# A change to a kernel

A Trainium2 kernel in raw Bass. Each change is traced through the code before it is run; then its result is given, and at the end why.

## The inputs

From the reference program:

~~~python
kernel_name = 'mk_prb_d1_jaxref_r4_40b166'
_drawn_inputs = setup_inputs
def setup_inputs(seed: int=0):
    np.random.seed(seed)
    _w = jnp.asarray
    def _L0_attn_setup():
        import jax, jax.numpy as jnp
        import numpy as np
        import math
        FACTOR = 1
        key = jax.random.key(seed)
        x = jax.random.normal(key, (8, 128, 1024), dtype=jnp.float32)
        return {'x': x}
    _L0_attn_in = _L0_attn_setup()
    def _L0_ffn_setup():
        import jax, jax.numpy as jnp
        import numpy as np
        _TRIPLES = [(1, 2, 3), (1, 4, 5), (1, 7, 6), (2, 4, 6), (2, 5, 7), (3, 4, 7), (3, 6, 5)]
        def _oct_struct():
            S = np.zeros((8, 8, 8), np.float32)
            S[0, 0, 0] = 1.0
            for i in range(1, 8):
                S[0, i, i] = 1.0
                S[i, 0, i] = 1.0
                S[i, i, 0] = -1.0
            for a, b, c in _TRIPLES:
                for x, y, z in ((a, b, c), (b, c, a), (c, a, b)):
                    S[x, y, z] = 1.0
                    S[y, x, z] = -1.0
            return jnp.asarray(S)
        S_OCT = _oct_struct()
        N_EMBD = 1024
        HIDDEN = 2732
        def ternary_dequant(W):
            scale = jnp.mean(jnp.abs(W))
            Wq = scale * jnp.clip(jnp.round(W / scale), -1.0, 1.0)
            return W + jax.lax.stop_gradient(Wq - W)
        def oct_ternary_linear(xp, W):
            Wq = ternary_dequant(W)
            M = jnp.einsum('jik,jod->koid', S_OCT, Wq)
            return jnp.einsum('...id,koid->...ko', xp, M)
        key = jax.random.key(seed)
        k1, k2, k3, k4 = jax.random.split(key, 4)
        B, T = (2, 512)
        d8, h8 = (N_EMBD // 8, HIDDEN // 8)
        std_in = 1.0 / np.sqrt(N_EMBD)
        std_h = 1.0 / np.sqrt(HIDDEN)
        return {'x': jax.random.normal(k1, (B, T, N_EMBD), jnp.float32), 'w_gate': jax.random.normal(k2, (8, h8, d8), jnp.float32) * std_in, 'w_up': jax.random.normal(k3, (8, h8, d8), jnp.float32) * std_in, 'w_down': jax.random.normal(k4, (8, d8, h8), jnp.float32) * std_h}
    _L0_ffn_in = _L0_ffn_setup()
    _d = {'L0_attn_x': _L0_attn_in['x'], 'L0_ffn_w_gate': _L0_ffn_in['w_gate'], 'L0_ffn_w_up': _L0_ffn_in['w_up'], 'L0_ffn_w_down': _L0_ffn_in['w_down']}
    _x0 = _d['L0_attn_x']
    _d['L0_attn_x'] = jax.random.normal(jax.random.fold_in(jax.random.key(seed), 1), (1, 2048, 1024), dtype=_x0.dtype)
    del _x0
    return _d
def setup_inputs(seed=0):
    import zlib
    import numpy as np
    out = dict(_drawn_inputs(seed))
    spreads = {}
    factors = {}
    for name, (base, spread) in spreads.items():
        noise = np.random.default_rng([zlib.crc32(name.encode()), seed]).standard_normal(out[name].shape)
        drawn = base * np.exp(spread * noise) if base else spread * noise
        out[name] = jnp.asarray(drawn.astype(out[name].dtype))
    for name, factor in factors.items():
        out[name] = (out[name] * factor).astype(out[name].dtype)
    return out
~~~

## The kernel

This version passes the check below. Parts that the changes do not touch are left out, as marked.

~~~python
def octonion_ffn_attention_kernel(nc, x, w_gate, w_up, w_down, dft, lag, out):
    import concourse.bass as bass
    from concourse import mybir
    from contextlib import ExitStack
    F32, F16, I32 = mybir.dt.float32, mybir.dt.float16, mybir.dt.int32
    ALU, ACT, AX = mybir.AluOpType, mybir.ActivationFunctionType, mybir.AxisListType
    P = 128
    ROWS, D = x.shape
    NJ, HB, DB = w_gate.shape
    NC = 3
    CH = -(-HB // NC)
    WIDE = tuple(len(range(c, HB, NC)) for c in range(NC))
    T = 256
    NT = T // P
    G = ROWS // T
    NTILE = ROWS // P
    N_W = NJ * HB * DB
    EPS = 1e-5
    XS = 512.0
    HS = 2.0 ** -7
    POWER = 1.0 / 4096.0
    MARGIN = 112.0
    LAG_SCALE = 16.0
    NL = lag.shape[2]
    NQ = dft.shape[1]
    TOP = 6
    STEPS = 35
    FEW = 64
    UP_SPECTRAL = (((0, 0, 10), (0, 11, 12), (1, 1, 13), (1, 10, 11), (2, 4, 8), (2, 15, 14), (3, 5, 15), (3, 14, 9)),
                   ((0, 6, 12), (0, 7, 8), (1, 12, 13), (1, 13, 9), (2, 2, 14), (2, 3, 10), (3, 8, 15), (3, 9, 11)))
    UP_TERMS = (((0, 18, 1), (0, 19, 5), (1, 20, 3), (1, 23, 6), (2, 16, 2), (2, 21, 4), (3, 17, 7), (3, 22, 0)),
                ((0, 19, 1), (0, 20, 6), (1, 18, 4), (1, 23, 2), (2, 21, 0), (2, 22, 5), (3, 16, 7), (3, 17, 3)))
    DOWN_SPECTRAL = (((0, 2, 9), (0, 9, 13), (1, 3, 12), (1, 8, 8), (2, 6, 11), (2, 13, 15), (3, 7, 14), (3, 12, 10)),
                     ((0, 0, 15), (0, 11, 8), (1, 1, 9), (1, 10, 14), (2, 4, 13), (2, 15, 10), (3, 5, 11), (3, 14, 12)))
    DOWN_TERMS = (((0, 20, 2), (0, 23, 7), (1, 16, 1), (1, 17, 5), (2, 18, 3), (2, 21, 4), (3, 19, 6), (3, 22, 0)),
                  ((0, 21, 2), (0, 24, 4), (1, 19, 0), (1, 20, 7), (2, 22, 5), (2, 23, 1), (3, 18, 6), (3, 25, 3)))
    UP_EIGHTS = ((16, 0, 1, 1), (17, 1, 3, -1), (20, 4, 2, 1), (22, 6, 2, -1))
    DOWN_EIGHTS = ((16, 0, 4, 1), (20, 4, 2, -1), (22, 6, 2, 1), (24, 0, 2, -1))
    NS, NSD = 24, 26
    DIRECTS = 2
# ... lines 41 to 46 left out
    DIRECT = [[(k // 2, j, 4 * (i % 2) + i // 2, -sign if k == 6 else sign) for (j, i), (k, sign) in product.items() if k % 2 == Y] for Y in range(2)]
# ... lines 48 to 52 left out
    OPEN = len(opening)
    units = [u for u, _ in opening]
# ... lines 55 to 67 left out
    N = len(units)
# ... lines 69 to 72 left out
    place = {u: n for n, u in enumerate(units)}
    bank = [b for _, b in opening] + [(n - OPEN + 3) % 4 for n in range(OPEN, N)]
    owner = {u: ([units[i] for i in range(n - 1, -1, -1) if bank[i] == bank[n] and units[i][0] != "-"] + [None])[0] for n, u in enumerate(units)}
    def is_direct(u):
        return u[0] in "GU" and u[1] == 0 and u[2] < DIRECTS
    def rank(kinds, direct=(False, True)):
        return {u: i for i, u in enumerate(u for u in units if u[0] in kinds and is_direct(u) in direct)}
# ... lines 80 to 85 left out
    g_no, u_no, n_no = rank("G"), rank("U"), rank("N")
    LAST = len(u_no) - 1
# ... lines 88 to 91 left out
            two = sorted(spare[:2])
            spare = spare[2:]
            halves[u[1:3]] = tuple(i for i, _ in two)
            free_after[u[1:3]] = [n for _, n in two if n]
        if u[0] == "N":
            spare += [(halves[u[1], c][u[2]], u) for c in range(NC) if (u[1], c) in halves]
    sum_at, var_at, rstd_at, norm_at, dot_at = {}, {}, {}, {}, {}
    for g in range(2, G):
        a, b = g - 2, g - 1
        if g == 2:
            rstd_at[u_no["U", 0, 1, 0]] = g
        else:
            sum_at[place["G", b, 0, 0]] = g
            var_at[place["U", b, 0, 0]], var_at[place["G", b, 0, 1]] = (g, 0), (g, 1)
            rstd_at[u_no["U", b, 0, 0]] = g
        norm_at[place["N", b - 1, 0]] = g
        dot_at[place["N", b - 1, 1]] = g
    rstd_at[0] = 1
    silu_at, product_at = {}, {}
    lags_at = {place[u] + 2: u for u in f_no if u[1] == 1}
    x_sums = {place[u] + 1: u for u in x_no if u[1] > 1}
# ... lines 113 to 133 left out
    with ctx:
        def sb(name, shape, dt):
            return ctx.enter_context(nc.sbuf_tensor(name, shape, dt))
        def sem(name):
            return ctx.enter_context(nc.semaphore(name))
        wg = sb("wg", [P, NC, NS, P], F16)
        wu = sb("wu", [P, NC, NS, P], F16)
# ... lines 141 to 159 left out
        asum = sums[:, :].rearrange("p (m i) -> p m i", i=4)
        tot, thr = few[:, 6:9], few[:, 9:12]
        gsc, ngsc, hsc, nhsc, osc, nosc, fs = [few[:, i:i + 1] for i in range(12, 19)]
        gsc4, ngsc4, hsc4, nhsc4 = [few[:, i:i + 1] for i in range(19, 23)]
        sm = sb("sm", [P, NTILE], F32)
        nm = sb("nm", [P, NTILE], F32)
        vr = sb("vr", [P, NTILE], F32)
        r0 = sb("r0", [P, NT], F32)
        rr = sb("rr", [P, NT], F32)
        rs = sb("rs", [P, NTILE], F32)
        nmrs = sb("nmrs", [P, NTILE], F32)
        onep = sb("onep", [P, NTILE], F32)
        mh = sb("mh", [P, NT], F32)
        dmin = sb("dmin", [P, NTILE], F32)
        dots = sb("dots", [P, NTILE], F32)
# ... lines 175 to 198 left out
        acc = ctx.enter_context(nc.psum_tensor("acc", [P, 4, 2, 512], F32))
        def bank_pair(n, rows=P):
            return acc[0:rows, bank[n], :, :]
# ... lines 202 to 208 left out
        x_mm = sem("x_mm"); spec_mm = sem("spec_mm"); term_mm = sem("term_mm"); part_mm = sem("part_mm"); part_out = sem("part_out"); dft_mm = sem("dft_mm"); lag_mm = sem("lag_mm"); flag_mm = sem("flag_mm")
        copied = sem("copied"); l1_done = sem("l1_done"); y_done = sem("y_done")
        xhi_done = sem("xhi_done"); neg_done = sem("neg_done"); xhs_done = sem("xhs_done"); xlo_done = sem("xlo_done"); x_ready = sem("x_ready"); fold_done = sem("fold_done")
        silu_done = sem("silu_done"); h_done = sem("h_done"); hhi_done = sem("hhi_done"); h_free = sem("h_free")
        hpair_done = sem("hpair_done"); hs_done = sem("hs_done"); hhs_done = sem("hhs_done"); h_ready = sem("h_ready")
        sum_done = sem("sum_done"); mean_done = sem("mean_done"); few_sum = sem("few_sum"); squared = sem("squared"); shift_done = sem("shift_done"); first_mean = sem("first_mean"); var_done = sem("var_done");
        newton = sem("newton"); ln_done = sem("ln_done"); onep_done = sem("onep_done"); norm_done = sem("norm_done"); dot_done = sem("dot_done")
        power_done = sem("power_done"); bound_done = sem("bound_done"); z_done = sem("z_done"); tail_mult = sem("tail_mult"); tail_high = sem("tail_high"); tail_odd = sem("tail_odd"); tail_pair = sem("tail_pair"); tail_sum = sem("tail_sum"); tail_ready = sem("tail_ready"); out_done = sem("out_done")
        chain = sem("chain"); flag_sum = sem("flag_sum"); flag_done = sem("flag_done"); dve_tick = sem("dve_tick")
        s_sem = {n: sem("slow_" + n) for n in ("x_in", "ex_in", "dve", "act", "st", "ob")}
        s_lag = sem("slow_lag"); s_add = sem("slow_add")
        x_rows = x.rearrange("(n p) d -> n p d", p=P)
        out_rows = out.rearrange("(n p) d -> n p d", p=P)
        block = ctx.enter_context(nc.Block())
        def operand(g, c, t, form, level):
            rows = slice(0, WIDE[c])
            if (g, c) == (G - 1, NC - 1):
                return xop[rows, G % 2, form, level, P * t:P * (t + 1)]
            return hop[rows, halves[g, c][t], form, level, :]
        def last_operands(t, first, level):
            return xop[0:CH, G % 2, first:first + 4, level, P * t:P * (t + 1)]
        def half_of(g, c, first, level):
            if (g, c) == (G - 1, NC - 1):
                return by_tile(xop[0:CH, G % 2, first:first + 4, level, :])
            a, b = halves[g, c]
            return hop[0:CH, a:b + 1:b - a, first:first + 4, level, :]
        def by_tile(a):
            return a.rearrange("p i (b t) -> p b i t", t=P)
# ... lines 237 to 240 left out
        def _(sp):
            def last_rows(m, w):
                sp.dma_start(stage[m][112:113, :].rearrange("p (j e) -> p j e", j=NJ),
                             w[:, NC * 112:NC * 113, :].rearrange("j (p c) d -> p j (c d)", c=NC)).then_inc(w_in[m], 16)
                sp.dma_start(stage[m][113:114, :].rearrange("p (j e) -> p j e", j=NJ)[:, :, 0:2 * DB],
                             w[:, NC * 113:HB, :].rearrange("j (p c) d -> p j (c d)", c=2)).then_inc(w_in[m], 16)
# ... lines 247 to 260 left out
            def load_x(g):
                sp.wait_ge(x_mm, x_no["X", g - 1, 1] + 1)
                sp.wait_ge(dot_done, NT * g)
                for t in range(NT):
                    sp.dma_start(xr[:, t, :], x_rows[NT * g + t, :, :]).then_inc(x_in[t], 16)
# ... lines 266 to 309 left out
            def take_banks(u):
                if owner[u]:
                    bank_free(owner[u])
            def sums_ready(u):
                t = ("T", "GU".index(u[0]), u[2])
                if t == ("T", 0, 0):
                    pe.wait_ge(first_slots, 1)
                else:
                    pe.wait_ge(slots_done, slots_no[t] + 1)
            def eights_ready(u):
                pe.wait_ge(eights_done, eights_no["T", "GU".index(u[0]), u[2]] + 1)
# ... lines 321 to 362 left out
            def idle_work(k):
                for _ in range(k):
                    nc.tensor.transpose(acc[:, 3, 1, 0:P], ident[:, :], ident[:, :])
            def x_unit(u):
                take_banks(u)
                pe.wait_ge(norm_done, NT * u[1] + NT)
                for i in range(4):
                    for t in range(NT):
                        j = 2 * i + u[2]
                        last = nc.tensor.transpose(acc[:, bank[place[u]], i // 2, T * (i % 2) + P * t:T * (i % 2) + P * (t + 1)],
                                                   xr[:, t, DB * j:DB * (j + 1)], ident[:, :])
                last.then_inc(x_mm, 1)
            def spectrum(u):
                take_banks(u)
                if u[1] == 0:
                    pe.wait_ge(tab_in, 32)
                pe.wait_ge(fold_done, u[1] + 1)
                pe.wait_ge(xhs_done, x_no["X", u[1], 0] + 1)
                for m in range(NQ):
                    for q in range(NQ):
                        fold = xop[:, u[1] % 2, 9, 0, :] if q == 0 else fold1[:, :]
                        last = nc.tensor.matmul(acc[:, bank[place[u]], 0, T * m:T * (m + 1)], dft_sb[:, q, P * m:P * (m + 1)], fold,
                                                start=m == 0 and q == 0, stop=m == NQ - 1 and q == NQ - 1)
                last.then_inc(dft_mm, 1)
            def lags(u):
                pe.wait_ge(power_done, f_no[u] + 1)
                for t in range(NT):
                    for m in range(NQ):
                        last = nc.tensor.matmul(acc[:, bank[place[u]], 1, NL * t:NL * (t + 1)], pw[:, m, P * t:P * (t + 1)], lag_sb[:, m, :],
                                                start=t == 0 and m == 0, stop=t == NT - 1 and m == NQ - 1)
                last.then_inc(lag_mm, 1)
# ... lines 394 to 410 left out
            def total(m, u):
                pe.wait_ge(abs_done[m], 4 if m == 0 else 1)
                nc.tensor.matmul(acc[:, bank[place[u]], 0, P - 4:P], ones[:, :], asum[:, m, :], start=True, stop=True).then_inc(total_mm, 1)
# ... lines 414 to 478 left out
            def second_half(v, banks=(0, 1)):
                if v[0] in "GU":
                    if v[3] == 0 and v[1:3] in ((0, 2), (1, 0), (1, 1)):
                        eights_ready(v)
                    pe.wait_ge(y_done, 4 * quad_no[v] + 4)
                    gate_up(place[v], v, 1)
                elif v[0] == "N":
                    pe.wait_ge(y_done, 4 * quad_no[v] + 4)
                    down(place[v], v, 1, banks=banks)
# ... lines 488 to 538 left out
        def _(act):
# ... lines 540 to 542 left out
            def dump(g):
                return pk[:, :, :, :].rearrange("p a i t -> p (a i t)") if g == 2 else junk[:, :]
            def row_sum(g, t):
                k = NT * g + t
                act.wait_ge(x_in[t], 16 * (g + 1))
                act.wait_ge(sum_done, k - 1)
                act.wait_ge(var_done, NT * g)
                if g == 2:
                    act.wait_ge(l1_done, 16)
                nc.scalar.activation(dump(g), xr[:, t, :], ACT.Copy, accum_out=sm[:, k:k + 1]).then_inc(sum_done, 1)
                if t == NT - 1:
                    act.wait_ge(sum_done, k)
                    nc.scalar.activation(nm[:, NT * g:NT * g + NT], sm[:, NT * g:NT * g + NT], ACT.Copy, scale=-1.0 / D).then_inc(mean_done, 1)
            def row_var(g, t):
                k = NT * g + t
                act.wait_ge(mean_done, g)
                act.wait_ge(sum_done, NT * g + 1)
                act.wait_ge(var_done, k)
                nc.scalar.activation(dump(g), xr[:, t, :], ACT.Square, bias=nm[:, k:k + 1], accum_out=vr[:, k:k + 1]).then_inc(var_done, 1)
            def normalise(g, t):
                k = NT * g + t
                act.wait_ge(ln_done, g + 1)
                nc.scalar.activation(xr[:, t, :], xr[:, t, :], ACT.Identity, bias=nmrs[:, k:k + 1], scale=rs[:, k:k + 1]).then_inc(norm_done, 1)
            def absolute_gate(half):
                act.wait_ge(zeroed, 1)
                if half == 0:
                    act.wait_ge(w_in[0], 48)
                else:
                    act.wait_ge(gate_rest, 16)
                quarter = NJ * NC * DB // 4
                cols = slice((2 * half + 1) * quarter, (2 * half + 2) * quarter)
                nc.scalar.activation(abs_junk[0:CH, cols], stage[0][0:CH, cols], ACT.Abs, accum_out=asum[0:CH, 0, 2 + half:3 + half]).then_inc(abs_done[0], 1)
            def absolute(m):
                act.wait_ge(w_in[m], 48 if m < 2 else 16)
                act.wait_ge(zeroed, 1)
                whole = NJ * NC * DB
                if m == 1:
                    act.wait_ge(abs_done[0], 4)
                    nc.scalar.activation(abs_junk[0:CH, 0:whole], stage[1][0:CH, :], ACT.Abs, accum_out=asum[0:CH, 1, 0:1]).then_inc(abs_done[1], 1)
                else:
                    act.wait_ge(abs_done[1], 1)
                    nc.scalar.activation(abs_junk[:, 0:NJ * HB], stage[2], ACT.Abs, accum_out=asum[:, 2, 0:1]).then_inc(abs_done[2], 1)
            def signs(u):
                _, m, c = u
# ... lines 587 to 597 left out
                for b in range(2):
                    nc.scalar.activation(wt[k % 2][0:rows, 4 * b:4 * b + 4, 0:cols],
                                         acc[0:rows, bank[n], b, :].rearrange("p (j d) -> p j d", j=4)[:, :, 0:cols],
                                         ACT.Sign, bias=thr[0:rows, m:m + 1]).then_inc(sign_done, 1)
            def negate(u):
                _, m, c = u
                act.wait_ge(tern_done, 2 * t_no[u] + 2)
                if u == ("T", 1, 1):
                    act.wait_ge(var_done, 2 * NT)
                nc.scalar.activation(negated[m, c][:, :, 0:WIDE[c]], (wg, wu)[m][:, c, 2 * NJ:3 * NJ, 0:WIDE[c]], ACT.Copy, scale=-1.0).then_inc(neg_done, 1)
            def eights(u):
                _, m, c = u
# ... lines 610 to 626 left out
            def odd_two(u):
                q = quad_no[u]
                rows = CH if u[0] in "GU" else P
                pair = bank_pair(place[u], rows)
                if q >= 2:
                    act.wait_ge(l1_done, 4 * q - 4)
                if u == ("G", 0, 2, 0):
                    act.wait_ge(var_done, 3 * NT)
                if u[0] == "X":
                    act.wait_ge(x_mm, x_no[u] + 1)
                    if u[1] == 0:
                        act.wait_ge(xlo_done, x_no[u] + 1)
                else:
                    act.wait_ge(spec_mm, sums_no[u] + 1)
                nc.scalar.activation(pk[0:rows, q % 2, :, :], pair[:, :, T:2 * T], ACT.Copy, scale=XS if u[0] == "X" else 1.0).then_inc(copied, 1)
            def x_high(u):
                act.wait_ge(x_mm, x_no[u] + 1)
                nc.scalar.activation(xop[:, u[1] % 2, 4 * u[2]:4 * u[2] + 4, 0, :], bank_pair(place[u]).rearrange("p b (i t) -> p (b i) t", t=T),
                                     ACT.Copy, scale=XS).then_inc(xhi_done, 1)
            def x_sums_high(u):
                act.wait_ge(y_done, 4 * quad_no[u] + 4)
                nc.scalar.activation(xop[:, u[1] % 2, NJ + 4 * u[2]:NJ + 4 * u[2] + 4, 0, :],
                                     bank_pair(place[u]).rearrange("p b (i t) -> p (b i) t", t=T), ACT.Copy).then_inc(xhs_done, 1)
            def power(u):
                act.wait_ge(dft_mm, f_no[u] + 1)
                nc.scalar.activation(pw[:, :, :].rearrange("p m t -> p (m t)"), acc[:, bank[place[u]], 0, :], ACT.Square, scale=POWER).then_inc(power_done, 1)
# ... lines 653 to 666 left out
            def h_high(u):
                _, g, c, Y = u
                m = u_no[u]
                h = hx[0:CH, m % 4, :, :]
                if m == 0:
                    act.wait_ge(abs_done[2], 1)
                if m < LAST:
                    act.wait_ge(h_done, m + 1)
                else:
                    act.wait_ge(tail_pair, 2)
                    h = last_h
                for v in free_after[g, c]:
                    act.wait_ge(term_mm, prod_no[v] + 1)
                nc.scalar.activation(half_of(g, c, 4 * Y, 0), by_tile(h), ACT.Copy).then_inc(hhi_done, 1)
            def h_sums_high(u):
                _, g, c, Y = u
                m = u_no[u]
                if m < LAST:
                    act.wait_ge(hs_done, 2 * m + 2)
                    sums = hs[:, 0:4, :]
                else:
                    act.wait_ge(tail_sum, 2)
                    sums = last_sums
                nc.scalar.activation(half_of(g, c, NJ + 4 * Y, 0), by_tile(sums), ACT.Copy).then_inc(hhs_done if m < LAST else tail_high, 1)
            for t in range(NT):
                act.wait_ge(few_sum, t + 1)
                if t:
                    act.wait_ge(squared, t)
                nc.scalar.activation(junk[:, :].bitcast(mybir.dt.bfloat16), xr[:, t, :], ACT.Square, bias=nmrs[:, t:t + 1], scale=-float(FEW), accum_out=vr[:, t:t + 1]).then_inc(squared, 1)
            absolute_gate(0)
            normalise(0, 0)
# ... lines 698 to 753 left out
            for n in range(OPEN, N + 8):
                if n in norm_at:
                    normalise(norm_at[n], 0)
                    normalise(norm_at[n], 1)
                if n in z_at:
                    g, t = z_at[n]
                    k = NT * g + t
                    act.wait_ge(zx_in[t], 16 * (g + 1))
                    act.wait_ge(onep_done, g + 1)
                    nc.scalar.activation(zx[:, t, :], zx[:, t, :], ACT.Identity, bias=nmrs[:, k:k + 1], scale=onep[:, k:k + 1]).then_inc(z_done, 1)
                early = n < N and inner.get(units[n]) in ("first", "up", "ahead")
                if early and inner[units[n]] == "ahead":
                    odd_two(units[n])
                if n in round_at:
                    h_sums_high(round_at[n])
                if early and inner[units[n]] != "ahead":
                    odd_two(units[n])
                if n in high_at:
                    h_high(high_at[n])
                if 2 <= n < N and units[n - 2] == ("U", G - 1, NC - 1, 1):
                    for b in range(2):
                        act.wait_ge(tail_mult, b + 1)
                        nc.scalar.activation(hx[0:CH, LAST % 4, 2 * b + 1, :], last_h[:, 2 * b + 1, :], ACT.Copy).then_inc(tail_odd, 1)
                if n < N:
                    u = units[n]
# ... lines 779 to 789 left out
                    eights(("T", 1, 1))
                if n in sum_at:
                    row_sum(sum_at[n], 0)
                    row_sum(sum_at[n], 1)
                if n in var_at:
                    row_var(*var_at[n])
            act.wait_ge(flag_done, 1)
            rows_left = act.value_load(flag[0:1, 0:1])
            with act.If(rows_left > 0):
                act.wait_ge(out_st, 16 * NTILE + 32)
                with act.Fori(0, NTILE) as n:
                    act.dma_start(slow_x[:, :], x[bass.ds(P * n, P), :]).then_inc(s_sem["x_in"], 16)
                    act.dma_start(slow_out[:, :], out[bass.ds(P * n, P), :]).then_inc(s_sem["x_in"], 16)
                    act.wait_ge(s_sem["ex_in"], n + 1)
                    nc.scalar.activation(slow_w[:, :], slow_corr[:, :], ACT.Exp, bias=slow_neg[:, :]).then_inc(s_sem["act"], 1)
                    act.wait_ge(s_sem["ob"], n + 1)
                    act.dma_start(out[bass.ds(P * n, P), :], slow_out[:, :]).then_inc(s_sem["st"], 16)
# ... lines 807 to 810 left out
        def _(dve):
            count = [0]
            def link(ins):
                count[0] += 1
                ins.then_inc(chain, 1)
                dve.wait_ge(chain, count[0])
            nc.vector.memset(asum[:, :, :], 0.0).then_inc(zeroed, 1)
            for wm in (wg, wu):
                nc.vector.memset(wm[:, :, :, WIDE[2]:P], 0.0).then_inc(padded, 1)
            dve.wait_ge(padded, 2)
            dve.wait_ge(zeroed, 1)
            def thresholds(m, u):
                dve.wait_ge(total_mm, m + 1)
                nc.vector.tensor_reduce(tot[:, m:m + 1], acc[:, bank[place[u]], 0, P - 4:P], AX.X, ALU.add).then_inc(total_read, 1)
                dve.wait_ge(total_read, m + 1)
                nc.vector.tensor_scalar_mul(thr[:, m:m + 1], tot[:, m:m + 1], 0.5 / N_W).then_inc(thr_done[m], 1)
                dve.wait_ge(thr_done[m], 1)
            def up_scales():
                nc.vector.tensor_scalar_mul(gsc[:, :], thr[:, 0:1], 0.5 / XS)
                nc.vector.tensor_scalar_mul(ngsc[:, :], thr[:, 0:1], -0.5 / XS)
                nc.vector.tensor_scalar_mul(gsc4[:, :], thr[:, 0:1], 2.0 / XS)
                nc.vector.tensor_scalar_mul(ngsc4[:, :], thr[:, 0:1], -2.0 / XS)
                link(nc.vector.reciprocal(hsc[:, :], thr[:, 0:1]))
                nc.vector.tensor_scalar_mul(nhsc[:, :], hsc[:, :], -HS / (8.0 * XS))
                nc.vector.tensor_scalar_mul(hsc4[:, :], hsc[:, :], HS / (2.0 * XS))
                link(nc.vector.tensor_scalar_mul(nhsc4[:, :], hsc[:, :], -HS / (2.0 * XS)))
                nc.vector.tensor_scalar_mul(hsc[:, :], hsc[:, :], HS / (8.0 * XS)).then_inc(scales_done, 1)
                dve.wait_ge(scales_done, 1)
            def out_scales():
                link(nc.vector.tensor_scalar(osc[:, :], thr[:, 0:1], thr[:, 1:2], 2.0 / HS, ALU.mult, ALU.mult))
                link(nc.vector.tensor_tensor(osc[:, :], osc[:, :], thr[:, 2:3], ALU.mult))
                link(nc.vector.tensor_scalar_mul(nosc[:, :], osc[:, :], -1.0))
            def weights_of(u):
                _, m, c = u
                rows, cols = (P, WIDE[c]) if m < 2 else (WIDE[c], DB)
                return rows, cols, (wg, wu)[m][:, c, 2 * NJ:3 * NJ, 0:cols] if m < 2 else wt[t_no[u] % 2][0:rows, :, 0:cols]
            def ternary(u):
                _, m, c = u
                k, n = t_no[u], place[u]
                rows, cols, val = weights_of(u)
                for b in range(2):
                    dve.wait_ge(sign_done, 2 * k + b + 1)
                    nc.vector.scalar_tensor_tensor(val[:, 4 * b:4 * b + 4, :],
                                                   acc[0:rows, bank[n], b, :].rearrange("p (j d) -> p j d", j=4)[:, :, 0:cols],
                                                   thr[0:rows, m:m + 1], wt[k % 2][0:rows, 4 * b:4 * b + 4, 0:cols], ALU.is_gt, ALU.min).then_inc(tern_done, 1)
            def weight_slots(u):
                _, m, c = u
# ... lines 858 to 866 left out
                nc.vector.tensor_tensor(s[:, 0:3:2, :, :], two[:, :, 0, :, :], two[:, :, 1, :, :], ALU.add)
                nc.vector.tensor_tensor(s[:, 1:4:2, :, :], two[:, :, 0, :, :], two[:, :, 1, :, :], ALU.subtract).then_inc(pairs_done, 1)
                dve.wait_ge(pairs_done, i + 1)
                for op, (a, alu) in enumerate(((0, ALU.add), (0, ALU.subtract), (1, ALU.add), (1, ALU.subtract))):
# ... lines 871 to 876 left out
            def dot(g, t):
                k = NT * g + t
                dve.wait_ge(norm_done, NT * g + NT)
                if k:
                    dve.wait_ge(dot_done, k)
                nc.vector.scalar_tensor_tensor(dj[:, :], xr[:, t, 0:D // 2], 1.0, xr[:, t, D // 2:D], ALU.mult, ALU.mult,
                                               accum_out=dots[:, k:k + 1]).then_inc(dot_done, 1)
            def bound():
                dve.wait_ge(bound_done, G)
                dve.wait_ge(ln_done, G)
                dve.wait_ge(dot_done, NTILE)
                link(nc.vector.tensor_tensor(hb[:, :], rs[:, :], rs[:, :], ALU.mult))
                link(nc.vector.tensor_scalar(hb[:, :], hb[:, :], -LAG_SCALE * D * EPS, LAG_SCALE * D, ALU.mult, ALU.add))
                link(nc.vector.scalar_tensor_tensor(hb[:, :], dots[:, :], -2.0 * LAG_SCALE, hb[:, :], ALU.mult, ALU.add))
                link(nc.vector.tensor_tensor(hb[:, :], hb[:, :], dmin[:, :], ALU.min))
                link(nc.vector.tensor_scalar(hb[:, :], hb[:, :], MARGIN * LAG_SCALE, None, ALU.is_lt))
                nc.vector.tensor_reduce(fs[:, :], hb[:, :], AX.X, ALU.add).then_inc(flag_sum, 1)
            def quad_parts(n, u):
                kind, q = u[0], quad_no[u]
                pair = bank_pair(n, P if kind in "NX" else CH)
                rows = pair.shape[0]
                four = [pair[:, i // 2, T * (i % 2):T * (i % 2 + 1)] for i in range(4)]
                odd = [pk[0:rows, q % 2, i, :] for i in range(2)]
                room = [bd[0:rows, q % 2, i, :] for i in range(2)]
                return four, odd, room
            def first_adds(n, u):
                kind, q = u[0], quad_no[u]
                (p0, p1, p2, _), (o1, o3), (b, d) = quad_parts(n, u)
                if kind == "X" and u[2] == 1:
                    b, d = d, b
                dve.wait_ge(copied, q + 1)
                if q >= 2:
                    dve.wait_ge(y_done, 4 * q - 4)
                if kind == "X":
                    nc.vector.scalar_tensor_tensor(b, p2, XS, o3, ALU.mult, ALU.add).then_inc(l1_done, 1)
                    dve.wait_ge(xlo_done, x_no[u] + 1)
                    nc.vector.scalar_tensor_tensor(p1, p0, XS, o1, ALU.mult, ALU.subtract).then_inc(l1_done, 1)
                    nc.vector.scalar_tensor_tensor(d, p2, XS, o3, ALU.mult, ALU.subtract).then_inc(l1_done, 1)
                    dve.wait_ge(l1_done, 4 * q + 2)
                    nc.vector.scalar_tensor_tensor(p0, p0, XS, o1, ALU.mult, ALU.add).then_inc(l1_done, 1)
                else:
                    nc.vector.tensor_tensor(b, p2, o3, ALU.add).then_inc(l1_done, 1)
                    nc.vector.tensor_tensor(p1, p0, o1, ALU.subtract).then_inc(l1_done, 1)
                    nc.vector.tensor_tensor(d, p2, o3, ALU.subtract).then_inc(l1_done, 1)
                    dve.wait_ge(l1_done, 4 * q + 2)
                    nc.vector.tensor_tensor(p0, p0, o1, ALU.add).then_inc(l1_done, 1)
# ... lines 923 to 988 left out
            def x_low(u):
                four = bank_pair(place[u]).rearrange("p b (i t) -> p (b i) t", t=T)
                at = 4 * u[2]
                dve.wait_ge(xhi_done, x_no[u] + 1)
                nc.vector.scalar_tensor_tensor(xop[:, u[1] % 2, at:at + 4, 1, :], four, XS, xop[:, u[1] % 2, at:at + 4, 0, :], ALU.mult, ALU.subtract).then_inc(xlo_done, 1)
            def x_adds(u):
                first_adds(place[u], u)
                second_adds(place[u], u)
            def x_sums_low(u):
                at = NJ + 4 * u[2]
                dve.wait_ge(xhs_done, x_no[u] + 1)
                nc.vector.tensor_tensor(xop[:, u[1] % 2, at:at + 4, 1, :], bank_pair(place[u]).rearrange("p b (i t) -> p (b i) t", t=T),
                                        xop[:, u[1] % 2, at:at + 4, 0, :], ALU.subtract).then_inc(x_ready, 1)
            def product(u):
                m = u_no[u]
                dve.wait_ge(term_mm, prod_no[u] + 1)
                dve.wait_ge(silu_done, m + 1)
                scale = ((hsc4, nhsc4) if is_direct(u) else (hsc, nhsc))[u[3]]
                nc.vector.scalar_tensor_tensor(hx[0:CH, m % 4, :, :], hx[0:CH, m % 4, :, :], scale[0:CH, :],
                                               bank_pair(place[u], CH).rearrange("p b (i t) -> p (b i) t", t=T), ALU.mult, ALU.mult).then_inc(h_done, 1)
            def least(u):
                dve.wait_ge(lag_mm, f_no[u] + 1)
                nc.vector.tensor_reduce(dmin[:, NT * u[1]:NT * u[1] + NT], acc[:, bank[place[u]], 1, :].rearrange("p (t l) -> p t l", t=NT),
                                        AX.X, ALU.min).then_inc(bound_done, 1)
            def output(v):
                _, g, t = v
                pair = bank_pair(place[v]).rearrange("p b e -> p (b e)")
                res = zx[:, t, :]
                most = D - DB
                half = D // 2
                dve.wait_ge(z_done, n_no[v] + 1)
                if v == ("N", G - 1, 1):
                    dve.wait_ge(part_mm, 1)
                    nc.vector.scalar_tensor_tensor(res[:, half:most], pair[:, half:most], osc[:, :], res[:, half:most], ALU.mult, ALU.add)
                    nc.vector.scalar_tensor_tensor(res[:, most:D], pair[:, most:D], nosc[:, :], res[:, most:D], ALU.mult, ALU.add).then_inc(part_out, 1)
                    dve.wait_ge(part_mm, 2)
                    nc.vector.scalar_tensor_tensor(res[:, T:half], pair[:, T:half], osc[:, :], res[:, T:half], ALU.mult, ALU.add).then_inc(part_out, 1)
                    dve.wait_ge(term_mm, prod_no[v] + 1)
                    nc.vector.scalar_tensor_tensor(res[:, 0:T], last_quarter, osc[:, :], res[:, 0:T], ALU.mult, ALU.add).then_inc(out_done, 1)
                else:
                    dve.wait_ge(term_mm, prod_no[v] + 1)
                    nc.vector.scalar_tensor_tensor(res[:, 0:most], pair[:, 0:most], osc[:, :], res[:, 0:most], ALU.mult, ALU.add)
                    nc.vector.scalar_tensor_tensor(res[:, most:D], pair[:, most:D], nosc[:, :], res[:, most:D], ALU.mult, ALU.add).then_inc(out_done, 1)
            def absolute_gate(half):
                if half == 0:
                    dve.wait_ge(w_in[0], 48)
                else:
                    dve.wait_ge(gate_rest, 16)
                quarter = NJ * NC * DB // 4
                cols = slice(2 * half * quarter, (2 * half + 1) * quarter)
                nc.vector.tensor_reduce(asum[0:CH, 0, half:half + 1], stage[0][0:CH, cols], AX.X, ALU.add, apply_absolute_value=True).then_inc(abs_done[0], 1)
            for t in range(NT):
                dve.wait_ge(x_in[t], 16)
                nc.vector.tensor_reduce(nmrs[:, t:t + 1], xr[:, t, 0:FEW], AX.X, ALU.add).then_inc(few_sum, 1)
                last = nc.vector.tensor_reduce(sm[:, t:t + 1], xr[:, t, :], AX.X, ALU.add)
            last.then_inc(sum_done, 1)
            dve.wait_ge(few_sum, NT)
            dve.wait_ge(sum_done, 1)
            nc.vector.scalar_tensor_tensor(rr[:, :], sm[:, 0:NT], -float(FEW) / D, nmrs[:, 0:NT], ALU.mult, ALU.add).then_inc(shift_done, 1)
            dve.wait_ge(shift_done, 1)
            nc.vector.scalar_tensor_tensor(r0[:, :], rr[:, :], float(D) / FEW ** 2, rr[:, :], ALU.mult, ALU.mult).then_inc(shift_done, 1)
            dve.wait_ge(shift_done, 2)
            dve.wait_ge(squared, NT)
            nc.vector.scalar_tensor_tensor(vr[:, 0:NT], vr[:, 0:NT], 1.0 / FEW ** 2, r0[:, :], ALU.mult, ALU.subtract).then_inc(var_done, NT)
            nc.vector.tensor_scalar_mul(nm[:, 0:NT], sm[:, 0:NT], -1.0 / D).then_inc(first_mean, 1)
            absolute_gate(0)
            dve.wait_ge(ln_done, 1)
            dve.wait_ge(first_mean, 1)
            nc.vector.tensor_scalar(xr[:, 1, :], xr[:, 1, :], nm[:, 1:2], rs[:, 1:2], ALU.add, ALU.mult).then_inc(norm_done, 1)
            absolute_gate(1)
            thresholds(0, ("T", 0, 0))
            x_low(("X", 0, 0))
            ternary(("T", 0, 0))
            x_low(("X", 0, 1))
# ... lines 1063 to 1101 left out
            for n in range(OPEN, N + 2):
# ... lines 1103 to 1110 left out
                if kind == "X":
                    x_low(u)
                if n in dot_at:
                    dot(dot_at[n], 0)
                    dot(dot_at[n], 1)
                at = inner.get(u)
                if u in quad_no:
                    first_adds(n, u)
                if kind == "X":
                    second_adds(n, u)
                if n in product_at and at != "gate":
                    v = product_at[n]
                    if u_no[v] < LAST:
                        product(v)
                    else:
                        dve.wait_ge(term_mm, prod_no[v] + 1)
                        dve.wait_ge(silu_done, LAST + 1)
                        split_last(v)
                v = units[n - 2] if n >= OPEN + 2 else ("",)
                if v[0] == "N" and at != "x":
                    output(v)
                elif v[0] == "F":
                    least(v)
                if at == "gate":
                    output(units[n - 3])
                if u in sums_no:
                    second_adds(n, u)
                if at == "gate":
                    product(product_at[n])
# ... lines 1140 to 1151 left out
                    def then(ins):
                        step[0] += 1
                        ins.then_inc(s_sem["dve"], 1)
                        dve.wait_ge(s_sem["dve"], STEPS * n + step[0])
                        dve.sem_inc(dve_tick, 1)
# ... lines 1157 to 1202 left out
        def _(pool):
            for m in range(2):
                nc.gpsimd.memset(up_stage[m][96:CH, :, 2, :], 0.0).then_inc(row_zero, 1)
                pool.wait_ge(row_zero, m + 1)
            nc.gpsimd.memset(ident[:, :], 0.0).then_inc(pchain, 1)
            nc.gpsimd.memset(ones[:, :], 1.0).then_inc(const_done, 1)
            pool.wait_ge(pchain, 1)
            nc.gpsimd.affine_select(out=ident[:, :], in_=ident[:, :], compare_op=ALU.not_equal, fill=1.0, base=0,
                                    pattern=[[-1, P]], channel_multiplier=1).then_inc(const_done, 1)
            nc.gpsimd.memset(mh[:, :], -0.5).then_inc(pchain, 1)
            pool.wait_ge(pchain, 2)
            def rstd(g):
                two = slice(NT * g, NT * g + NT)
                pool.wait_ge(var_done, NT * g + NT)
                if g:
                    pool.wait_ge(ln_done, g)
                nc.gpsimd.tensor_scalar(vr[:, two], vr[:, two], 1.0 / D, EPS, ALU.mult, ALU.add).then_inc(newton, 1)
                pool.wait_ge(newton, 6 * g + 1)
                nc.gpsimd.tensor_tensor(r0[:, :], vr[:, two], mh[:, :], ALU.pow).then_inc(newton, 1)
                pool.wait_ge(newton, 6 * g + 2)
                nc.gpsimd.tensor_tensor(rr[:, :], r0[:, :], r0[:, :], ALU.mult).then_inc(newton, 1)
                pool.wait_ge(newton, 6 * g + 3)
                nc.gpsimd.tensor_tensor(rr[:, :], rr[:, :], vr[:, two], ALU.mult).then_inc(newton, 1)
                pool.wait_ge(newton, 6 * g + 4)
                nc.gpsimd.tensor_scalar(rr[:, :], rr[:, :], -0.5, 1.5, ALU.mult, ALU.add).then_inc(newton, 1)
                pool.wait_ge(newton, 6 * g + 5)
                nc.gpsimd.tensor_tensor(rs[:, two], r0[:, :], rr[:, :], ALU.mult).then_inc(newton, 1)
                pool.wait_ge(newton, 6 * g + 6)
                if g == 0:
                    pool.wait_ge(first_mean, 1)
                nc.gpsimd.tensor_tensor(nmrs[:, two], nm[:, two], rs[:, two], ALU.mult).then_inc(ln_done, 1)
                nc.gpsimd.tensor_scalar_add(onep[:, two], rs[:, two], 1.0).then_inc(onep_done, 1)
            rstd(0)
            first = wg[:, 0, :, 0:WIDE[0]]
            two = first[:, 2 * NJ:3 * NJ, :].rearrange("p (b i v) d -> p b i v d", b=2, i=2)
            s = tt[1][:, :, :, 0:WIDE[0]]
            pool.wait_ge(tern_done, 2)
            nc.gpsimd.tensor_tensor(s[:, 0:3:2, :, :], two[:, :, 0, :, :], two[:, :, 1, :, :], ALU.add)
            nc.gpsimd.tensor_tensor(s[:, 1:4:2, :, :], two[:, :, 0, :, :], two[:, :, 1, :, :], ALU.subtract).then_inc(first_pairs, 1)
            pool.wait_ge(first_pairs, 1)
            for op, (a, alu) in enumerate(((0, ALU.add), (0, ALU.subtract), (1, ALU.add), (1, ALU.subtract))):
                last = nc.gpsimd.tensor_tensor(first[:, 4 * op:4 * op + 4, :].rearrange("p (b v) d -> p b v d", b=2),
                                               s[:, a:a + 1, :, :].broadcast_to([P, 2, 2, WIDE[0]]), s[:, 2:4, :, :], alu)
            last.then_inc(first_slots, 1)
            for u, m in u_no.items():
# ... lines 1248 to 1252 left out
                h = hx[0:CH, m % 4, :, :]
                pool.wait_ge(h_done, m + 1)
                if m == 0:
                    pool.wait_ge(slots_done, slots_no["T", 0, 1] + 1)
                if m:
                    pool.wait_ge(hs_done, 2 * m)
                nc.gpsimd.tensor_tensor(hs[:, 4:8:2, :], h[:, 0:4:2, :], h[:, 1:4:2, :], ALU.add)
                nc.gpsimd.tensor_tensor(hs[:, 5:8:2, :], h[:, 0:4:2, :], h[:, 1:4:2, :], ALU.subtract).then_inc(hpair_done, 1)
                pool.wait_ge(hpair_done, m + 1)
                if m:
                    pool.wait_ge(h_ready, m)
                nc.gpsimd.tensor_tensor(hs[:, 0:2, :], hs[:, 4:6, :], hs[:, 6:8, :], ALU.add).then_inc(hs_done, 1)
                nc.gpsimd.tensor_tensor(hs[:, 2:4, :], hs[:, 4:6, :], hs[:, 6:8, :], ALU.subtract).then_inc(hs_done, 1)
                if u == ("U", 0, 2, 0):
                    pool.wait_ge(h_free, m + 1)
                else:
                    pool.wait_ge(hhi_done, m + 1)
                    nc.gpsimd.tensor_tensor(half_of(g, c, 4 * Y, 1), by_tile(h), half_of(g, c, 4 * Y, 0), ALU.subtract).then_inc(h_free, 1)
                pool.wait_ge(hhs_done, m + 1)
                pool.wait_ge(hs_done, 2 * m + 2)
                nc.gpsimd.tensor_tensor(half_of(g, c, NJ + 4 * Y, 1), by_tile(hs[:, 0:4, :]), half_of(g, c, NJ + 4 * Y, 0), ALU.subtract).then_inc(h_ready, 1)
def kernel(L0_attn_x, L0_ffn_w_gate, L0_ffn_w_up, L0_ffn_w_down):
    import numpy as _np
# ... lines 1276 to 1278 left out
    L, P = 1024, 128
# ... lines 1280 to 1297 left out
    args = [nc.dram_tensor(n, a.shape, _mybir.dt.from_np(a.dtype), kind="ExternalInput").ap() for n, a in arrays.items()]
    out = nc.dram_tensor("out_y", (2048, L), _mybir.dt.float32, kind="ExternalOutput").ap()
# ... lines 1300 to 1303 left out
~~~

## The check

Each version is built for the chip and then run in the instruction-level simulator with its race detector on. The run must end, and the outputs must be finite and agree with the reference within bounds. A version can fail by a data race, a semaphore race, a deadlock, NaN or inf, wrong values, a read of memory that it has not written, or a refusal by the build. The simulator fills memory that was never written with NaN and refuses most reads of bytes that still belong to an earlier tile. The race detector takes semaphore waits and drains, with what follows from them, as order. Queue order serves between TensorE's matmuls and transposes, except in the row-tile case below; on another engine it does not order a compute instruction's write after an earlier compute instruction's read, whatever the distance. It also counts as data races, when nothing orders them, two engines on one PSUM bank and 32-partition quadrant, reads included; two matmuls from different row tiles of one tiling mode into one bank and quadrant; and two Pool instructions in which different Q7 cores both read or both write the same 16 partitions, the cores being counted from each operand's start partition. A wait on an engine's compute instruction covers its earlier compute instructions. Most reads of SBUF or PSUM bytes last written under another tensor's name are refused, padding included.

## Change 1, to the kernel above

~~~diff
--- before.py
+++ after.py
@@ -95,7 +95,7 @@
             free_after[u[1:3]] = [n for _, n in two if n]
         if u[0] == "N":
             spare += [(halves[u[1], c][u[2]], u) for c in range(NC) if (u[1], c) in halves]
-    sum_at, var_at, rstd_at, norm_at, dot_at = {}, {}, {}, {}, {}
+    sum_at, var_at, rstd_at, norm_at, dot_at, power_at, refine_at = {}, {}, {}, {}, {}, {}, {}
     for g in range(2, G):
         a, b = g - 2, g - 1
         if g == 2:
@@ -103,7 +103,8 @@
         else:
             sum_at[place["G", b, 0, 0]] = g
             var_at[place["U", b, 0, 0]], var_at[place["G", b, 0, 1]] = (g, 0), (g, 1)
-            rstd_at[u_no["U", b, 0, 0]] = g
+            power_at[u_no["U", b - 1, 2, 1]] = g
+            refine_at[place["G", b, 1, 0]] = g
         norm_at[place["N", b - 1, 0]] = g
         dot_at[place["N", b - 1, 1]] = g
     rstd_at[0] = 1
@@ -165,6 +166,8 @@
         nm = sb("nm", [P, NTILE], F32)
         vr = sb("vr", [P, NTILE], F32)
         r0 = sb("r0", [P, NT], F32)
+        hv = sb("hv", [P, NT], F32)
+        one_half = sb("one_half", [P, 1], F32)
         rr = sb("rr", [P, NT], F32)
         rs = sb("rs", [P, NTILE], F32)
         nmrs = sb("nmrs", [P, NTILE], F32)
@@ -212,7 +215,7 @@
         silu_done = sem("silu_done"); h_done = sem("h_done"); hhi_done = sem("hhi_done"); h_free = sem("h_free")
         hpair_done = sem("hpair_done"); hs_done = sem("hs_done"); hhs_done = sem("hhs_done"); h_ready = sem("h_ready")
         sum_done = sem("sum_done"); mean_done = sem("mean_done"); few_sum = sem("few_sum"); squared = sem("squared"); shift_done = sem("shift_done"); first_mean = sem("first_mean"); var_done = sem("var_done");
-        newton = sem("newton"); ln_done = sem("ln_done"); onep_done = sem("onep_done"); norm_done = sem("norm_done"); dot_done = sem("dot_done")
+        newton = sem("newton"); scaled = sem("scaled"); power_of = sem("power_of"); refined = sem("refined"); half_set = sem("half_set"); ln_done = sem("ln_done"); onep_done = sem("onep_done"); norm_done = sem("norm_done"); dot_done = sem("dot_done")
         power_done = sem("power_done"); bound_done = sem("bound_done"); z_done = sem("z_done"); tail_mult = sem("tail_mult"); tail_high = sem("tail_high"); tail_odd = sem("tail_odd"); tail_pair = sem("tail_pair"); tail_sum = sem("tail_sum"); tail_ready = sem("tail_ready"); out_done = sem("out_done")
         chain = sem("chain"); flag_sum = sem("flag_sum"); flag_done = sem("flag_done"); dve_tick = sem("dve_tick")
         s_sem = {n: sem("slow_" + n) for n in ("x_in", "ex_in", "dve", "act", "st", "ob")}
@@ -559,6 +562,31 @@
                 act.wait_ge(sum_done, NT * g + 1)
                 act.wait_ge(var_done, k)
                 nc.scalar.activation(dump(g), xr[:, t, :], ACT.Square, bias=nm[:, k:k + 1], accum_out=vr[:, k:k + 1]).then_inc(var_done, 1)
+            def scale_var(g):
+                two = slice(NT * g, NT * g + NT)
+                act.wait_ge(var_done, NT * g + NT)
+                act.wait_ge(ln_done, g)
+                nc.scalar.activation(hv[:, :], vr[:, two], ACT.Copy, scale=-0.5 / D, bias=-0.5 * EPS).then_inc(scaled, 1)
+                act.wait_ge(scaled, 2 * (g - 3) + 1)
+                nc.scalar.activation(vr[:, two], vr[:, two], ACT.Copy, scale=1.0 / D, bias=EPS).then_inc(scaled, 1)
+            def refine(g):
+                two = slice(NT * g, NT * g + NT)
+                i = 7 * (g - 3)
+                act.wait_ge(power_of, g - 2)
+                act.wait_ge(half_set, 1)
+                nc.scalar.activation(rr[:, :], r0[:, :], ACT.Square).then_inc(refined, 1)
+                act.wait_ge(refined, i + 1)
+                for t in range(NT):
+                    nc.scalar.activation(rr[:, t:t + 1], rr[:, t:t + 1], ACT.Identity, bias=one_half[:, :], scale=hv[:, t:t + 1]).then_inc(refined, 1)
+                for t in range(NT):
+                    k = NT * g + t
+                    act.wait_ge(refined, i + 2 + t)
+                    nc.scalar.activation(rs[:, k:k + 1], rr[:, t:t + 1], ACT.Identity, bias=r0[:, t:t + 1], scale=r0[:, t:t + 1]).then_inc(refined, 1)
+                for t in range(NT):
+                    k = NT * g + t
+                    act.wait_ge(refined, i + 4 + t)
+                    nc.scalar.activation(nmrs[:, k:k + 1], nm[:, k:k + 1], ACT.Copy, scale=rs[:, k:k + 1]).then_inc(refined, 1)
+                nc.scalar.activation(onep[:, two], rs[:, two], ACT.Copy, bias=1.0).then_inc(ln_done, 1)
             def normalise(g, t):
                 k = NT * g + t
                 act.wait_ge(ln_done, g + 1)
@@ -768,6 +796,8 @@
                     h_sums_high(round_at[n])
                 if early and inner[units[n]] != "ahead":
                     odd_two(units[n])
+                if n in refine_at:
+                    refine(refine_at[n])
                 if n in high_at:
                     h_high(high_at[n])
                 if 2 <= n < N and units[n - 2] == ("U", G - 1, NC - 1, 1):
@@ -793,6 +823,8 @@
                     row_sum(sum_at[n], 1)
                 if n in var_at:
                     row_var(*var_at[n])
+                    if var_at[n][1] == NT - 1:
+                        scale_var(var_at[n][0])
             act.wait_ge(flag_done, 1)
             rows_left = act.value_load(flag[0:1, 0:1])
             with act.If(rows_left > 0):
@@ -814,10 +846,6 @@
                 count[0] += 1
                 ins.then_inc(chain, 1)
                 dve.wait_ge(chain, count[0])
-            nc.vector.memset(asum[:, :, :], 0.0).then_inc(zeroed, 1)
-            for wm in (wg, wu):
-                nc.vector.memset(wm[:, :, :, WIDE[2]:P], 0.0).then_inc(padded, 1)
-            dve.wait_ge(padded, 2)
             dve.wait_ge(zeroed, 1)
             def thresholds(m, u):
                 dve.wait_ge(total_mm, m + 1)
@@ -1042,7 +1070,6 @@
                 nc.vector.tensor_reduce(nmrs[:, t:t + 1], xr[:, t, 0:FEW], AX.X, ALU.add).then_inc(few_sum, 1)
                 last = nc.vector.tensor_reduce(sm[:, t:t + 1], xr[:, t, :], AX.X, ALU.add)
             last.then_inc(sum_done, 1)
-            dve.wait_ge(few_sum, NT)
             dve.wait_ge(sum_done, 1)
             nc.vector.scalar_tensor_tensor(rr[:, :], sm[:, 0:NT], -float(FEW) / D, nmrs[:, 0:NT], ALU.mult, ALU.add).then_inc(shift_done, 1)
             dve.wait_ge(shift_done, 1)
@@ -1053,7 +1080,6 @@
             nc.vector.tensor_scalar_mul(nm[:, 0:NT], sm[:, 0:NT], -1.0 / D).then_inc(first_mean, 1)
             absolute_gate(0)
             dve.wait_ge(ln_done, 1)
-            dve.wait_ge(first_mean, 1)
             nc.vector.tensor_scalar(xr[:, 1, :], xr[:, 1, :], nm[:, 1:2], rs[:, 1:2], ALU.add, ALU.mult).then_inc(norm_done, 1)
             absolute_gate(1)
             thresholds(0, ("T", 0, 0))
@@ -1114,6 +1140,8 @@
                     dot(dot_at[n], 0)
                     dot(dot_at[n], 1)
                 at = inner.get(u)
+                if n >= OPEN + 2 and units[n - 2][0] == "F":
+                    least(units[n - 2])
                 if u in quad_no:
                     first_adds(n, u)
                 if kind == "X":
@@ -1129,8 +1157,6 @@
                 v = units[n - 2] if n >= OPEN + 2 else ("",)
                 if v[0] == "N" and at != "x":
                     output(v)
-                elif v[0] == "F":
-                    least(v)
                 if at == "gate":
                     output(units[n - 3])
                 if u in sums_no:
@@ -1211,6 +1237,10 @@
                                     pattern=[[-1, P]], channel_multiplier=1).then_inc(const_done, 1)
             nc.gpsimd.memset(mh[:, :], -0.5).then_inc(pchain, 1)
             pool.wait_ge(pchain, 2)
+            nc.gpsimd.memset(one_half[:, :], 0.5).then_inc(half_set, 1)
+            nc.gpsimd.memset(asum[:, :, :], 0.0).then_inc(zeroed, 1)
+            for wm in (wg, wu):
+                nc.gpsimd.memset(wm[:, :, :, WIDE[2]:P], 0.0).then_inc(padded, 1)
             def rstd(g):
                 two = slice(NT * g, NT * g + NT)
                 pool.wait_ge(var_done, NT * g + NT)
@@ -1263,6 +1293,10 @@
                     pool.wait_ge(h_ready, m)
                 nc.gpsimd.tensor_tensor(hs[:, 0:2, :], hs[:, 4:6, :], hs[:, 6:8, :], ALU.add).then_inc(hs_done, 1)
                 nc.gpsimd.tensor_tensor(hs[:, 2:4, :], hs[:, 4:6, :], hs[:, 6:8, :], ALU.subtract).then_inc(hs_done, 1)
+                if m in power_at:
+                    of = power_at[m]
+                    pool.wait_ge(scaled, 2 * (of - 2))
+                    nc.gpsimd.tensor_tensor(r0[:, :], vr[:, NT * of:NT * of + NT], mh[:, :], ALU.pow).then_inc(power_of, 1)
                 if u == ("U", 0, 2, 0):
                     pool.wait_ge(h_free, m + 1)
                 else:
~~~

### Trace

1. The diff, hunk by hunk.
- Schedule: `power_at` and `refine_at` are created. For g >= 3, `rstd_at[u_no["U", b, 0, 0]] = g` is replaced by entries in these two.
- Buffers: `hv` [128,2] and `one_half` [128,1], both F32, 12 bytes per partition together.
- Semaphores: `scaled`, `power_of`, `refined`, `half_set`.
- ACT: `scale_var` (vr, hv) and `refine` (rr, r0, hv, rs, nmrs, onep, ln_done), with calls in the main loop.
- DVE: the memsets of asum, wg and wu go, with `wait_ge(padded, 2)`. The waits on `few_sum` and `first_mean` go. `least` moves ahead of `first_adds`.
- Pool: memsets of one_half, asum, wg and wu, and the `pow` at `power_at`.

2. Constants. ROWS = 2048 and T = 256, so G = 8, NT = 2 and NTILE = 16. HB = 341, so CH = 114 and WIDE = (114, 114, 113). The loop `for g in range(2, G)` covers g = 2..7, and the new path serves g = 3..7.

3. Do the moved memsets race? The wg memset covers columns 113:128, and `ternary(("T", 0, 0))` on DVE writes columns 0:114, so column 113 overlaps. DVE passes `dve.wait_ge(ln_done, 1)` before that ternary. Pool raises ln_done in `rstd(0)`, issued after the memsets, and a wait on an engine's compute instruction covers its earlier compute instructions. Pool's own later write of `first` follows `pool.wait_ge(newton, 1)`, which also comes after the memsets. For asum, ACT and DVE both wait `zeroed` 1, now raised by Pool. Pool needs nothing from DVE before that memset, so no cycle starts there. What `abs_junk` occupies is left out, so nothing is concluded about it.

4. Are the removed DVE waits covered? The read of nmrs follows `dve.wait_ge(sum_done, 1)`. That increment sits on the last reduce, after both few_sum reduces, and ACT's `row_sum(1, 0)` itself waits sum_done 1, so it cannot supply the value. For nm, `rstd(0)` waits `first_mean` 1 before the instruction that raises ln_done to 1, so DVE's ln_done wait implies it. Both removals hold.

5. `least` moved. It still waits `lag_mm`, and its bank is read no later than before. Whether the PE can raise lag_mm without this iteration's `first_adds` depends on the left-out PE loop and the left-out ACT placement of `power`. That stays undecided.

6. `scale_var(3)` by hand. It waits var_done 8 and ln_done 3. Pool's rstd(0), rstd(1) and rstd(2) supply ln_done = 3. The first activation writes hv = -0.5·v and takes scaled to 1. The wait for 2·0+1 = 1 orders the read of vr before its overwrite, and scaled becomes 2. Pool waits 2·(3-2) = 2 and then takes `pow` into r0. For g = 7 the values are 9 and 10, and Pool waits 10. These agree.

7. `refine(3)`, i = 0. power_of 1 is met by one pow. refined runs: square 1, the two hv steps 2 and 3, rs 4 and 5, nmrs 6 and 7. The waits are 1; 2 and 3; 4 and 5, each matching its producer. `onep` reads both rs columns after refined 5. The value is r0·(0.5 - 0.5·v·r0²) + r0, the same Newton step as Pool's. For g = 7, i = 28 and the counts continue. one_half is written by Pool and guarded by `half_set`.

8. Does r0 or hv get overwritten early? scale_var(4) waits ln_done 4, raised by the final instruction of refine(3), before hv is rewritten. Pool's next write of r0 waits scaled 4, which follows that. Reuse is ordered. The two engines raising ln_done are also ordered: refine(3) comes after a wait for 3.

9. Pool's new wait on `scaled` lies in the trip for U(g-2, 2, 1), while ACT raises it at G(g-1, 0, 1). The order of the units is built in left-out lines, so a cycle here, or refine falling after `norm_at`, cannot be read off.

10. What else did the replaced rstd(g) raise? Its end is:
`nc.gpsimd.tensor_tensor(nmrs[:, two], ...).then_inc(ln_done, 1)`
`nc.gpsimd.tensor_scalar_add(onep[:, two], ...).then_inc(onep_done, 1)`
In refine the last line is `nc.scalar.activation(onep[:, two], rs[:, two], ACT.Copy, bias=1.0).then_inc(ln_done, 1)`. Nothing in the new path raises `onep_done`.

11. Who waits on it? In the ACT loop, unchanged by the diff: `act.wait_ge(onep_done, g + 1)` ahead of the zx activation, with `g, t = z_at[n]`. Count the increments: rstd(0) gives 1, rstd_at[0] = 1 gives 2, rstd_at at U(0,1,0) = 2 gives 3. No entry of rstd_at remains for g = 3..7. The count stops at 3.

12. Does a trip with g >= 3 exist? The lines filling z_at are left out, but `output(v)` waits `z_done` at `n_no[v] + 1`, and the N units run through ("N", G - 1, 1), ranks up to 15. The printed increment of z_done is that activation. The trips for g = 0, 1, 2 need 1, 2, 3 and pass. The trip for g = 3 needs onep_done 4 and never gets it.
Could a left-out line raise it? In the passing version rstd supplied all eight values one per group, and the diff adds no increment, so none is expected to make up the missing five.

13. Consequence. ACT is a single in-order stream, so it stops at that wait. z_done stays at 6, DVE stops in `output(("N", 3, 0))` needing 7, and the banks of later units are not freed. PE and Pool run dry behind them. ln_done does not help, since the blocked line names the other semaphore.

14. Weighing. The arithmetic, the buffer reuse and the moved memsets trace clean as far as printed. Steps 5 and 9 leave possible orderings open, and those would also be hangs. The missing onep_done increments stall ACT on every schedule at the first z trip of group 3. The forecast is a deadlock.

Verdict before the run: it deadlocks (chance of passing: 4 in 100).

### Result

The version deadlocked.

~~~text
DeadlockException: Deadlock detected!
simulate(): machine quiescent with 42 timeline(s) still parked — deadlock:
  core 0 I-10090: parked on SemWait { wait: SyncWait { sync_type: semaphore, id: 141, ant_name: Some("copied"), wait_mode: sem_ge_imm, wait_value: Some(63), wait_reg: None }, receive_overhead_ns: 11 }
  core 0 I-115: parked on SemWait { wait: SyncWait { sync_type: semaphore, id: 183, ant_name: Some("out_done"), wait_mode: sem_ge_imm, wait_value: Some(7), wait_reg: None }, receive_overhead_ns: 0 }
  core 0 I-11839: parked on SemWait { wait: SyncWait { sync_type: semaphore, id: 156, ant_name: Some("hhs_done"), wait_mode: sem_ge_imm, wait_value: Some(25), wait_reg: None }, receive_overhead_ns: 8 }
  core 0 I-4119: parked on SemWait { wait: SyncWait { sync_type: semaphore, id: 150, ant_name: Some("silu_done"), wait_mode: sem_ge_imm, wait_value: Some(27), wait_reg: None }, receive_overhead_ns: 29 }
~~~

## Trying a fix

Steps 10 to 12 found it: `onep_done` stops at 3. The parked `out_done` 7 is the store of N(3, 0), rank 6. From group 3 on, the z activation can wait for `ln_done`, which `refine` raises on the `onep` write itself.

~~~diff
--- before.py
+++ after.py
@@ -788,5 +788,5 @@
                     k = NT * g + t
                     act.wait_ge(zx_in[t], 16 * (g + 1))
-                    act.wait_ge(onep_done, g + 1)
+                    act.wait_ge(ln_done if g > 2 else onep_done, g + 1)
                     nc.scalar.activation(zx[:, t, :], zx[:, t, :], ACT.Identity, bias=nmrs[:, k:k + 1], scale=onep[:, k:k + 1]).then_inc(z_done, 1)
                 early = n < N and inner.get(units[n]) in ("first", "up", "ahead")
~~~

For groups 3 to 7 `ln_done` reaches g + 1 exactly when `onep` is written, with `nmrs` written earlier on the same engine. Groups 0 to 2 keep `onep_done`, because Pool raises `ln_done` before writing `onep`. The parked values lie in group 4, so the new exchange between ACT and Pool likely ran for groups 3 and 4. A left-out wait on `onep_done`, or a race that the deadlock hid, remains the risk. A pass is likely. Chance of passing: 83 in 100.

The patched version passed the check.

The message prints four of the 42 parked waits, and none of the four is on `onep_done`. The pass confirms that the missing increments caused the deadlock; the patched version was not run on a chip. The patch cures the fault, gives up no part of the change and asks for no more order than `onep` needs. "The parked values lie in group 4" does not fit `out_done` 7, which belongs to group 3. The store that waits there is a left-out line, so naming it was a guess. Raising `onep_done` in `refine` would be another place for the cure; that was not run.

## Why change 1 failed

The deciding rule is a count: a wait for a value above the total that all increments reach is never met. Before the change each `rstd(g)` raised `onep_done` once, for all eight groups. The Trainium skill's "Debugging Trainium Hangs" lists unsatisfiable semaphore waits as a cause of hangs, so a chip would hang too; not run.

The trace in hindsight. The forecast was right, and steps 10 to 12 decided it.

Step 13 is likely false in "DVE stops in `output(("N", 3, 0))` needing 7". The only printed wait on `copied` is in DVE's `first_adds`, which stands before `output(v)` in an iteration. The message has a wait for 63 on it, so q = 62, and DVE likely stopped at that line.

Steps 5 and 9 left the place of `least` and the `scaled` wait open over left-out lines. The patched version keeps both changes, so neither deadlocks or races in the check. Step 12 rested partly on the unseen `z_at`, inferred from the N units.

To carry over. When part of a routine's calls move to another engine, list every semaphore the old routine raised, add up what the remaining calls and the new code raise on each, and compare the total with the largest value any unchanged wait asks for.
